# A change to a kernel

A Trainium2 kernel in raw Bass. Each change is traced through the code before it is run; then its result is given, and at the end why.

## The inputs

The reference program's inputs, by name, type and shape:

~~~text
L0_attn_x: float32 [4, 512, 256]
L0_attn_Wqkv: float32 [256, 768]
L0_attn_bqkv: float32 [768]
L0_attn_Wout: float32 [256, 256]
L0_attn_bout: float32 [256]
L0_ffn_gate_w: float32 [8, 256]
L0_ffn_gate_b: float32 [8]
L0_ffn_w1: float32 [8, 512, 256]
L0_ffn_b1: float32 [8, 512]
L0_ffn_w2: float32 [8, 256, 256]
L0_ffn_b2: float32 [8, 256]
L1_attn_Wq: float32 [256, 256]
L1_attn_bq: float32 [256]
L1_attn_Wk: float32 [128, 256]
L1_attn_bk: float32 [128]
L1_attn_Wv: float32 [128, 256]
L1_attn_bv: float32 [128]
L1_attn_Wo: float32 [256, 256]
L1_attn_bo: float32 [256]
L1_attn_rand_matrix: float32 [8, 16]
L1_ffn_W1: float32 [1024, 256]
L1_ffn_W2: float32 [256, 1024]
L1_ffn_W3: float32 [1024, 256]
~~~

## The kernel

This version passes the check below. Parts that the changes do not touch are left out, as marked.

~~~python
from contextlib import ExitStack
import numpy as np
import concourse.bass as bass
from concourse import mybir
ALU = mybir.AluOpType
ACT = mybir.ActivationFunctionType
F32 = mybir.dt.float32
F32R = mybir.dt.float32r
U32 = mybir.dt.uint32
I32 = mybir.dt.int32
AX_X = mybir.AxisListType.X
P = 128
BATCH, SEQ, D = 4, 512, 256
TOKENS = BATCH * SEQ
TILES = TOKENS // P
BATCH_P = P // BATCH
BT = SEQ // P
KC = D // P
EPS = 1e-5
E, I = 8, 256
IC = I // P
HID = 1024
HC = HID // P
H, HD = 16, 16
HALF = HD // 2
HKV = 8
MASK = -10000.0
SK = 64
NB = 2 * -(-((2 * TOKENS + E * (P - 1)) // P) // 2)
PAIRS = NB // 2
REAL = 2 * TOKENS
LO_ROW = 32
ROUND_P = 1.5 * 2.0 ** 23 * P
REC_W1 = KC * 2 * I
REC_W2 = IC * D
REC = REC_W1 + REC_W2 + 2 * IC
def f32(ap):
    return ap.bitcast(F32)
# ... lines 39 to 53 stand in the diff
        s = lambda n: sem(f"{tag}_{n}")
        self.stats_done = s("stats_done")
        self.var_done = s("var_done")
        self.eps_done = s("eps_done")
        self.rstd_done = s("rstd_done")
        self.xn_done = s("xn_done")
        self.turned = s("turned")
        self.hi_done = s("hi_done")
        self.lo_done = s("lo_done")
    def xn(self):
        return self.g.xn if self.rows is None else self.rows
    def slot(self, b):
        return b % self.slots if isinstance(b, int) else 0
    def stats(self, dve, b, x_block):
        nc, g, q = self.nc, self.g, self.slot(b)
        for i in range(BT):
            last = nc.vector.bn_stats(g.bn6[:, q, i, :], x_block(i))
        last.then_inc(self.stats_done, 1)
        dve.wait_ge(self.stats_done, 1)
        dve.wait_ge(self.stats_done, b + 1)
        for i in range(BT):
            last = nc.vector.bn_aggr(g.bn2[:, q, i, :], g.bn6[:, q, i, :])
        last.then_inc(self.var_done, 1)
    def stats_of_tile(self, b, i, x_block):
        self.nc.vector.bn_stats(self.g.bn6[:, self.slot(b), i, :], x_block(i)).then_inc(self.stats_done, 1)
    def variance(self, dve, b, stats_done):
        nc, g, q = self.nc, self.g, self.slot(b)
        dve.wait_ge(self.stats_done, stats_done)
        for i in range(BT):
            last = nc.vector.bn_aggr(g.bn2[:, q, i, :], g.bn6[:, q, i, :])
        last.then_inc(self.var_done, 1)
    def normalise_tiles(self, b, tiles, x_block):
        nc, g, q = self.nc, self.g, self.slot(b)
        for i in tiles:
            last = nc.vector.tensor_scalar(self.xn()[:, q, i, :], x_block(i), g.bn2[:, q, i, 0:1],
                                           g.rstd[:, q, i:i + 1], ALU.subtract, ALU.mult)
        return last
# ... lines 91 to 98 left out
    def normalise(self, dve, b, x_block):
# ... lines 100 to 103 left out
        for i in range(BT):
            last = nc.vector.tensor_scalar(self.xn()[:, q, i, :], x_block(i), g.bn2[:, q, i, 0:1],
                                           g.rstd[:, q, i:i + 1], ALU.subtract, ALU.mult)
# ... lines 107 to 121 left out
    def low(self, dve, b, banks, xt_hi, xt_lo):
        dve.wait_ge(self.hi_done, b + 1)
        self.nc.vector.tensor_tensor(xt_lo, self.g.ps[:, banks:banks + KC, :], f32(xt_hi),
                                     ALU.subtract).then_inc(self.lo_done, 1)
# ... lines 126 to 179 left out
def program(nc, ins, out):
    with ExitStack() as ctx:
        sb = lambda n, shape, dt=F32: ctx.enter_context(nc.sbuf_tensor(n, shape, dt))
        sem = lambda n: ctx.enter_context(nc.semaphore(n))
        g = Shared()
        g.ps = ctx.enter_context(nc.psum_tensor("ps", [P, 8, 512], F32))
# ... lines 186 to 221 left out
        upper = lambda c, n, shape: [c.enter_context(nc.sbuf_tensor(f"{n}{q}", shape, F32R, side="right"))
# ... lines 223 to 228 left out
        g.w1 = upper(ctx, "w1_", [P, KC, HID])
# ... lines 230 to 242 left out
        ctx.enter_context(nc.sbuf_tensor("w_space", [P, one], F32, side="right"))
        g.lqkv = upper(ctx, "lqkv", [P, KC, 2 * D])
        g.lout = upper(ctx, "lout", [P, KC, D])
# ... lines 246 to 275 left out
class Region:
    def __init__(self, nc, ctx, name, size):
# ... lines 278 to 280 left out
        ctx.enter_context(nc.sbuf_tensor(name, [P, size // 4], F32))
# ... lines 282 to 318 left out
def experts_stage(nc, g, ins, which, x_dram, f):
    with ExitStack() as ctx:
        tag = f"moe{which}"
        sb = lambda n, shape, dt=F32: ctx.enter_context(nc.sbuf_tensor(f"{tag}_{n}", shape, dt))
        sem = Semaphores(nc, ctx, tag)
# ... lines 324 to 340 left out
        b1_row = sb("b1_row", [P, 2 * IC * P], F32R)
        b2_row = sb("b2_row", [P, D], F32R)
        AHEAD = 3
        xs = sb("xs", [P, AHEAD, 2, D])
        units = Region(nc, ctx, f"{tag}_units", 20480)
        b1_src = units("b1_src", [P, 2 * IC, P])
        b1_hi = units("b1_hi", [P, 2 * IC * P], F32R)
        b2_src = units("b2_src", [P, D])
        b2_hi = units("b2_hi", [P, D], F32R)
        units.again()
        sig = units("sig", [P, 2, IC, P])
        y = units("y", [P, 2, 2, IC, P])
        yb = [units(f"yb{q}", [P, 2, 2, IC, P], F32R) for q in range(2)]
        made = units("made", [P, 2, 2, D])
        had_r = units("had_r", [P, 2, P], F32R)
        if which == 1:
            w3_raw = sb("w3_raw", [P, KC, HID])
        wide = Region(nc, ctx, f"{tag}_wide", 16384)
        g.xn = wide("xn", [P, BATCH, BT, D])
        wide.again()
        slot_row = wide("slot_row", [P, 2 * TILES, P], F32R)
        wide.again()
        part = [wide(f"part{q}", [P, HC, D], F32R) for q in range(2)]
        narrow = Region(nc, ctx, f"{tag}_narrow", 16384)
        xt = [narrow(f"xt{q}", [P, 2, KC, SEQ], F32R) for q in range(2)]
        narrow.again()
        pick = narrow("pick", [P, 2, TILES, E])
        total = narrow("total", [P, E, TILES])
        ahead = narrow("ahead", [P, E, TILES])
        place = narrow("place", [P, E, TILES])
        spot = narrow("spot", [P, 2, TILES, E])
        past = narrow("past", [P, NB, E])
        slot_is = narrow("slot_is", [P, 2 * TILES, NB])
        slot_token = narrow("slot_token", [P, 2 * TILES, NB], F32R)
        index_f = narrow("index_f", [P, 6, NB])
        narrow.again()
# ... lines 377 to 399 stand in the diff
        sig_done, gate_done, y_done, y_turned = sem("sig_done"), sem("gate_done"), sem("y_done"), sem("y_turned")
        yhi_done, ylo_done, o_ready, out_done = sem("yhi_done"), sem("ylo_done"), sem("o_ready"), sem("out_done")
        if which == 0:
            norm = Norm(nc, sem, g, "norm", BATCH)
            choice = Choice(nc, sem, g, norm, lambda q, b: xt[q][:, b % 2, :, :], across, 2)
        split = lambda t, name: [(t[0][:, k, :], t[1][:, k, :], ins[name][:, k, :]) for k in range(KC)]
        flat = lambda ap: ap.rearrange("p a n -> p (a n)")
        if which == 0:
            jobs = split(g.wqkv, "wqkv") + split(g.wout, "wout")
        else:
            jobs = [(flat(had_r[:, :, :]), later[:, 0:2 * P], flat(ins["had"]))]
# ... lines 411 to 424 stand in the diff
            if which == 0:
                for b in range(BATCH):
                    sp.dma_start(g.x[:, b * BT:(b + 1) * BT, :], x_dram[:, b * BT:(b + 1) * BT, :]) \
                        .then_inc(x_here[b], 16)
                    if b == 0:
                        sp.dma_start(g.ident[:, :], ins["ident"]).then_inc(consts, 16)
            def record(e):
                to = f32(w[1 if e < E - LOADED else 0][:, e, :])
                sp.dma_start(to, ins["moe"][e][:, 0:REC_W1 + REC_W2]).then_inc(rec_here[e], 16)
            def stored_low(e):
                sp.dma_start(f32(w[1][:, e, :]), g.low_dram[e - E // 2]).then_inc(low_here[e], 16)
            def biases():
                sp.wait_ge(zeroed, 1)
                for r in (0, LO_ROW):
                    sp.dma_start(b2_src[r:r + E, :], ins["b2"]).then_inc(b2_here, 16)
                sp.dma_start(b1_all[:, :, :], ins["moe"].rearrange("e p n -> p e n")[:, :, REC_W1 + REC_W2:REC]) \
                    .then_inc(b1_here, 16)
            if which == 0:
                sp.dma_start(g.gate_w[:, :, :], ins["gate_w"]).then_inc(small_here, 16)
                sp.dma_start(g.gate_b[:, :], ins["gate_b"].rearrange("(a e) -> a e", a=1).partition_broadcast(P)) \
                    .then_inc(small_here, 16)
                sp.dma_start(g.iota[:, :], ins["iota"]).then_inc(small_here, 16)
                biases()
                for e in range(E // 2):
                    record(e)
                for b in range(BATCH):
                    sp.wait_ge(norm.xn_done, b + 1)
                    sp.dma_start(by_tiles(g.xn_dram[:, :], b), g.xn[:, b, :, :]).then_inc(xn_stored, 16)
                    record(E // 2 + b)
            else:
                record(0)
                record(1)
                biases()
                for e in range(2, E):
                    record(e)
                for e in range(E - LOADED, E):
                    stored_low(e)
                sp.wait_ge(rows_out, 1)
                sp.dma_start(g.route_dram, route_rows[:, :]).then_inc(rows_stored, 16)
                sp.wait_ge(rows_stored, 16)
                sp.dma_start(route_back[:, :, :], g.route_dram.rearrange("(r t) p -> r (t p)", r=2)
                             .rearrange("r (p a) -> p r a", a=TILES)).then_inc(route_here, 16)
            sp.wait_ge(owner_done, 1)
            for j, (hi, _, source) in enumerate(jobs):
# ... lines 469 to 472 left out
                if which == 0 and j == len(jobs) - 1:
                    sp.wait_ge(lo_split, E)
                    for e in range(E // 2, E):
                        sp.wait_ge(x_turned, len(jobs) + 4 + 2 * (e - E // 2))
                        sp.dma_start(g.low_dram[e - E // 2], f32(w[1][:, e, :])).then_inc(low_stored, 16)
# ... lines 478 to 481 left out
            if which == 1:
                sp.dma_start(w3_raw[:, :, :], ins["w3"]).then_inc(w3_here, 16)
            for s in range(2):
                sp.wait_ge(scattered[s], 16 * PAIRS)
            if which == 0:
                sp.wait_ge(low_stored, 16 * (E // 2))
# ... lines 488 to 496 left out
        @block.gpsimd
        def _(pool):
            if which == 0:
                constants(nc, pool, g, pool_const)
            nc.gpsimd.memset(b1_src[:, :, :], 0.0)
            nc.gpsimd.memset(b2_src[:, :], 0.0).then_inc(zeroed, 1)
            pool.wait_ge(zeroed, 1)
# ... lines 504 to 510 left out
            if which == 0:
                pool.wait_ge(xn_stored, 16 * BATCH)
# ... lines 513 to 535 left out
        @block.tensor
        def _(pe):
# ... lines 538 to 542 left out
            if which == 0:
                pe.wait_ge(consts, 16)
                norm.turn(pe, 0, 4)
                norm.turn(pe, 1, 6)
                pe.wait_ge(gate_split, 2)
# ... lines 548 to 551 left out
                pe.wait_ge(both_done, 1)
# ... lines 553 to 573 left out
            if which == 1:
                turn_biases()
                pe.wait_ge(route_done, 2)
                nc.tensor.transpose(g.ps[0:2 * TILES, 7, 0:P], route[:, :, :].rearrange("p r t -> p (r t)"),
                                    g.ident[:, :]).then_inc(route_turned, 1)
# ... lines 579 to 582 left out
            if which == 1:
                pe.wait_ge(lo_split, E - LOADED)
                spin(nc, g, 4, 6)
            pe.wait_ge(hi_split, E)
            pe.wait_ge(lo_split, E - LOADED)
            if which == 1:
                for e in range(E - LOADED, E):
                    pe.wait_ge(low_here[e], 16)
# ... lines 591 to 651 left out
            if which == 1:
# ... lines 653 to 663 left out
                last.then_inc(mixed, 1)
                f.first_norm.turn(pe, 0, 0)
        @block.scalar
        def _(act):
            def high(e):
                act.wait_ge(rec_here[e], 16)
                raw = w[1 if e < E - LOADED else 0]
                nc.scalar.activation(w[0][:, e, :], f32(raw[:, e, :]), ACT.Copy).then_inc(hi_split, 1)
# ... lines 672 to 675 left out
            def high_biases():
                act.wait_ge(b2_here, 32)
# ... lines 678 to 703 left out
            else:
# ... lines 705 to 708 left out
                act.wait_ge(route_turned, 1)
                nc.scalar.activation(route_rows[:, :], g.ps[0:2 * TILES, 7, 0:P], ACT.Copy, scale=0.5) \
                    .then_inc(rows_out, 1)
# ... lines 712 to 747 left out
            if which == 1:
                act.wait_ge(w3_here, 16)
                act.wait_ge(later_lo, len(jobs))
                act.wait_ge(y_done, PAIRS)
                nc.scalar.activation(g.w3[0][:, :, :], w3_raw[:, :, :], ACT.Copy).then_inc(w3_hi, 1)
                act.wait_ge(mixed, 1)
                nc.scalar.activation(flat(g.w2[0][:, :, :]), flat(g.ps[:, 4:8, :]), ACT.Copy, scale=HID ** -0.5) \
                    .then_inc(w2_hi, 1)
                f.first_norm.high(act, 0, 0, f.xt[0][:, 0, :, :])
        @block.vector
        def _(dve):
# ... lines 759 to 764 left out
            def low_weights(e):
                dve.wait_ge(hi_split, e + 1)
                nc.vector.tensor_tensor(w[1][:, e, :], f32(w[1][:, e, :]), f32(w[0][:, e, :]), ALU.subtract) \
                    .then_inc(lo_split, 1)
            def choose(b):
                choice.choose(dve, b, b % 2)
            def gate_parts():
                dve.wait_ge(small_here, 48)
                nc.vector.tensor_copy(g.gate_r[:, :, 0, :], g.gate_w[:, :, :]).then_inc(gate_split, 1)
                dve.wait_ge(consts, 16)
                nc.vector.tensor_tensor(g.both[:, :], g.ident[0:2 * E, 0:E], g.ident[0:2 * E, E:2 * E],
                                        ALU.add).then_inc(both_done, 1)
                dve.wait_ge(gate_split, 1)
                nc.vector.tensor_tensor(g.gate_r[:, :, 1, :], g.gate_w[:, :, :], f32(g.gate_r[:, :, 0, :]),
                                        ALU.subtract).then_inc(gate_split, 1)
# ... lines 780 to 810 left out
            nc.vector.tensor_tensor(margin[:, :], g.top[:, :, 1], g.top[:, :, 0], ALU.subtract).then_inc(margin_done, 1)
# ... lines 812 to 835 left out
            nc.vector.tensor_tensor(flat_of(ahead), flat_of(total), in_tile, ALU.subtract).then_inc(routed, 1)
            dve.wait_ge(routed, 5)
            nc.vector.tensor_scalar(padded, padded, ROUND_P, None, ALU.subtract).then_inc(routed, 1)
# ... lines 839 to 844 left out
            nc.vector.tensor_tensor(starts, ends, padded, ALU.subtract).then_inc(routed, 1)
            dve.wait_ge(routed, 10)
            nc.vector.tensor_tensor(starts, starts, ahead[:, :, 0], ALU.subtract).then_inc(routed, 1)
# ... lines 848 to 862 left out
            nc.vector.tensor_scalar(pos[:, 1, :], pos[:, 1, :], ROUND_P, None, ALU.subtract).then_inc(routed, 1)
            dve.wait_ge(routed, 16)
            nc.vector.tensor_tensor(pos[:, 2, :], pos[:, 0, :], pos[:, 1, :], ALU.subtract)
# ... lines 866 to 871 left out
            if which == 0:
                dve.wait_ge(xn_stored, 16 * BATCH)
# ... lines 874 to 910 left out
            def low_x(j):
                dve.wait_ge(xhi_done, j + 1)
                nc.vector.tensor_tensor(xb[1][:, j % 2, :, :, :].rearrange("p i k s -> p (i k s)"), x_bank(j),
                                        f32(xb[0][:, j % 2, :, :, :]).rearrange("p i k s -> p (i k s)"),
                                        ALU.subtract).then_inc(xlo_done, 1)
# ... lines 916 to 927 left out
            def low_y(j):
                dve.wait_ge(yhi_done, j + 1)
                nc.vector.tensor_tensor(yb[1][:, j % 2, :, :, :].rearrange("p i c s -> p (i c s)"), Y_BANK,
                                        f32(yb[0][:, j % 2, :, :, :]).rearrange("p i c s -> p (i c s)"),
                                        ALU.subtract).then_inc(ylo_done, 1)
            def low_later(j):
                dve.wait_ge(later_hi, j + 1)
                hi, lo, _ = jobs[j]
                nc.vector.tensor_tensor(lo, later[:, 0:hi.shape[1]], f32(hi), ALU.subtract).then_inc(later_lo, 1)
# ... lines 937 to 950 left out
            if which == 1:
                dve.wait_ge(w3_hi, 1)
                nc.vector.tensor_tensor(g.w3[1][:, :, :], w3_raw[:, :, :], f32(g.w3[0][:, :, :]), ALU.subtract)
                for b in range(BATCH):
                    dve.wait_ge(x_here[b], 16)
                dve.wait_ge(route_here, 16)
# ... lines 957 to 964 left out
                dve.wait_ge(w2_hi, 1)
def attention_stage(nc, g, ins):
    with ExitStack() as ctx:
        sb = lambda n, shape, dt=F32: ctx.enter_context(nc.sbuf_tensor(f"att_{n}", shape, dt))
        sem = Semaphores(nc, ctx, "att")
        early = Region(nc, ctx, "att_early", 2 * 3 * D * 4 + BATCH * 2 * BT * D * 4)
# ... lines 971 to 975 left out
        turns = Region(nc, ctx, "att_turns", 8192)
# ... lines 977 to 997 left out
        consts, zeroed, ready, cleared = sem("consts"), sem("zeroed"), sem("ready"), sem("cleared")
        b_hi_done, b_row_done = sem("b_hi_done"), sem("b_row_done")
        bv_hi_done, bv_lo_done, bv_ps, bout_done = sem("bv_hi_done"), sem("bv_lo_done"), sem("bv_ps"), sem("bout_done")
        combined = sem("combined")
        xn_done, xt_ps, xhi_done, xlo_done = sem("xn_done"), sem("xt_ps"), sem("xhi_done"), sem("xlo_done")
        qk_ps, qk_out, v_ps, v_out = sem("qk_ps"), sem("qk_out"), sem("v_ps"), sem("v_out")
        a_done, b_done, rot_done, hi_done, lo_done = (
            sem("a_done"), sem("b_done"), sem("rot_done"), sem("hi_done"), sem("lo_done"))
        q_ps, q_out, k_ps, k_out = sem("q_ps"), sem("q_out"), sem("k_ps"), sem("k_out")
        shift_here = [sem(f"shift_here{q}") for q in range(2)]
        s_ps, max_done, st_ps, exp_done, causal = sem("s_ps"), sem("max_done"), sem("st_ps"), sem("exp_done"), sem("causal")
        pv_done, sum_out, sum_turned, inv_done, context_done = (
            sem("pv_done"), sem("sum_out"), sem("sum_turned"), sem("inv_done"), sem("context_done"))
        ct_ps, chi_done, clo_done, out_ps, x_biased, x_added = (
            sem("ct_ps"), sem("chi_done"), sem("clo_done"), sem("out_ps"), sem("x_biased"), sem("x_added"))
        x_stored = sem("x_stored")
        xn_stored = [sem(f"xn_stored{b}") for b in range(BATCH)]
        norm = Norm(nc, sem, g, "norm", BATCH)
        after = Norm(nc, sem, g, "after", 2)
        choice = Choice(nc, sem, g, after, lambda q, b: xt[q][:, :, :], qk[0:2 * E, :, :], 2)
        STEPS = 3
        WIDTH = (H // 2) * STEPS
        ALL = BATCH * WIDTH
        LAG = 7
        SCORES = ((0, 1), (2,), (3,))
        SHIFTED = ((0,), (1,), (2, 3))
        PAIR = H // 2
        CARRY = 2
        part = lambda j: sum((BT - a) * P for a in range(j))
        LAST = BATCH - 1
        AFTER = ((5, LAST * WIDTH + 1), (5, LAST * WIDTH + 7), (5, None), (2, None))
        bank_of = lambda m: AFTER[m][0]
        PIECES_OF = {2 * WIDTH + 3: (0, (0, 1)), 2 * WIDTH + 4: (0, (2,)), 2 * WIDTH + 6: (0, (3,)),
                     2 * WIDTH + 10: (0, (BT,)), 2 * WIDTH + 21: (0, (BT + 2,)), 2 * WIDTH + 22: (0, (BT + 3,)),
                     3 * WIDTH + 1: (1, (0, 1)), 3 * WIDTH + 2: (1, (2, 3)), 3 * WIDTH + 3: (1, (BT,)),
                     3 * WIDTH + 5: (1, (BT + 2,)), 3 * WIDTH + 6: (1, (BT + 3,)),
                     ALL + 1: (2, range(BT + 1)), ALL + 3: (2, (BT + 2, BT + 3))}
        RSTD_AT = {2 * WIDTH + 11: 0, 3 * WIDTH + 4: 1, ALL + 2: 2}
# ... lines 1036 to 1042 stand in the diff
            sp.dma_start(rope_c[:, :, :], ins["rope_c"]).then_inc(consts, 16)
            sp.dma_start(rope_s[:, :, :], ins["rope_s"]).then_inc(consts, 16)
            sp.dma_start(mask[:, :], ins["mask"]).then_inc(consts, 16)
            sp.dma_start(bout[:, :], row(ins["bout"]).partition_broadcast(P)).then_inc(consts, 16)
            for k in range(KC):
                sp.dma_start(b_v[:, k:k + 1], ins["bqkv"][2 * D + k * P:2 * D + (k + 1) * P]
                             .rearrange("(p a) -> p a", a=1)).then_inc(consts, 16)
            sp.wait_ge(zeroed, 1)
            for r in (0, LO_ROW):
                sp.dma_start(b_src[r:r + 1, :], row(ins["bqkv"])).then_inc(consts, 16)
            load_back(sp, g, 1)
            for b in range(2, BATCH):
                sp.wait_ge(g.back_here[b - 2], 32)
                load_back(sp, g, b)
            def place_shift(w):
                sp.wait_ge(q_out, w + CARRY + 1)
                for a in range(2):
                    at = 64 * a + 3 * HD
                    sp.dma_start(f32(qt[at:at + 1, w % 4, :]), f32(qt[at + 1:at + 2, (w + CARRY) % 4, :])) \
                        .then_inc(shift_here[w % 2], 16)
            def store_x(b):
                sp.wait_ge(x_added, 2 * b + 2)
                sp.dma_start(by_tiles(g.turned_dram[0], b), g.x[:, b * BT:(b + 1) * BT, :]).then_inc(x_stored, 16)
            def store_xn(b):
                sp.wait_ge(after.xn_done, b + 1)
                sp.dma_start(by_tiles(g.xn_dram[:, :], b), g.xn[:, b % 2, :, :]).then_inc(xn_stored[b], 16)
            for w in range(BATCH * PAIR):
                place_shift(w)
            for b in range(2, BATCH):
                store_x(b)
                store_xn(b)
            sp.wait_ge(x_stored, 16 * BATCH)
            for b in range(BATCH):
                sp.wait_ge(xn_stored[b], 16)
        CONSTS = 16 * 8
        @block.gpsimd
        def _(pool):
            nc.gpsimd.memset(b_src[:, :], 0.0).then_inc(zeroed, 1)
# ... lines 1081 to 1086 left out
            pool.wait_ge(consts, CONSTS)
# ... lines 1088 to 1105 left out
            def low(n):
# ... lines 1107 to 1109 left out
                for s, (stack, hi, lo) in enumerate(((q_stack, 0, 1), (k_stack, 0, 2))):
                    last = nc.gpsimd.tensor_tensor(stack[:, b % 2, i, :, lo * HD:(lo + 1) * HD], halves[:, s, :, :],
                                                   f32(stack[:, b % 2, i, :, hi * HD:(hi + 1) * HD]), ALU.subtract)
                last.then_inc(lo_done, 1)
            def keep_causal(t):
                w, step = t // STEPS, t % STEPS
                pool.wait_ge(exp_done, 2 * t + 2)
                for j in SHIFTED[step]:
                    block = probs[:, w % 3, :, part(j):part(j) + P]
                    last = nc.gpsimd.affine_select(block, block, [[0, 2], [1, P]], ALU.is_ge, 0.0, base=0,
# ... lines 1120 to 1154 left out
        @block.tensor
# ... lines 1156 to 1455 left out
        @block.scalar
        def _(act):
# ... lines 1458 to 1494 left out
            def store_xn(b):
                act.wait_ge(after.xn_done, b + 1)
                nc.scalar.dma_start(by_tiles(g.xn_dram[:, :], b), g.xn[:, b % 2, :, :]).then_inc(xn_stored[b], 16)
# ... lines 1498 to 1525 left out
            act.wait_ge(consts, CONSTS)
# ... lines 1527 to 1598 left out
        @block.vector
        def _(dve):
            tiles = lambda b: (lambda i: g.x[:, b * BT + i, :])
            def normalise(b):
# ... lines 1603 to 1605 left out
                for i in range(BT):
                    last = nc.vector.tensor_scalar(xn[:, i, :], g.x[:, b * BT + i, :], g.bn2[:, b, i, 0:1],
                                                   g.rstd[:, b, i:i + 1], ALU.subtract, ALU.mult)
                last.then_inc(xn_done, 1)
            def low_x(b, k, bank):
                dve.wait_ge(xhi_done, 2 * b + k + 1)
                nc.vector.tensor_tensor(xt[1][:, k, :], g.ps[:, bank, :], f32(xt[0][:, k, :]), ALU.subtract) \
# ... lines 1613 to 1667 left out
            def low_context(b, k, bank):
                dve.wait_ge(chi_done, 2 * b + k + 1)
                nc.vector.tensor_tensor(ct[1][:, k, :], g.ps[:, bank, :], f32(ct[0][:, k, :]), ALU.subtract) \
# ... lines 1671 to 1676 left out
            def may_overwrite(m):
# ... lines 1678 to 1681 left out
                else:
                    dve.wait_ge(xn_stored[m - 2], 16)
# ... lines 1684 to 1737 left out
            nc.vector.tensor_tensor(ct[1][:, :, 0:P], b_v[:, :].unsqueeze(2).to_broadcast([P, KC, P]),
                                    f32(ct[0][:, :, 0:P]), ALU.subtract).then_inc(bv_lo_done, 1)
# ... lines 1740 to 1815 left out
                for m in at_step(t, 4):
                    choice.choose(dve, m, bank_of(m) + 1)
                for m in at_step(t, 1):
                    after.low(dve, m, bank_of(m), xt[0][:, :, :], xt[1][:, :, :])
                if t - 1 in GROUP_TURNS:
                    normalise_group(*GROUP_TURNS[t - 1])
                elif t == ALL + 7:
                    low_context(LAST, 0, 4)
            normalise_group(3, 0)
            after.low(dve, 2, bank_of(2), xt[0][:, :, :], xt[1][:, :, :])
            low_context(LAST, 1, 4)
            for half in range(2):
                add(LAST, half, 2 + half)
                dve.wait_ge(x_added, 2 * LAST + half + 1)
                for piece in (2 * half, 2 * half + 1):
                    after.stats_of_tile(LAST, piece, tiles(LAST))
            after.variance(dve, LAST, BT * BATCH)
            choice.choose(dve, 2, bank_of(2) + 1)
            dve.wait_ge(after.rstd_done, BATCH)
            may_overwrite(LAST)
            after.normalise_tiles(LAST, range(BT), tiles(LAST)).then_inc(after.xn_done, 1)
            after.low(dve, LAST, bank_of(LAST), xt[0][:, :, :], xt[1][:, :, :])
            choice.choose(dve, LAST, bank_of(LAST) + 1)
def hadamard_stage(nc, g, ins, which, out, stored, f):
    with ExitStack() as ctx:
        tag = f"had{which}"
        sb = lambda n, shape, dt=F32: ctx.enter_context(nc.sbuf_tensor(f"{tag}_{n}", shape, dt))
        sem = Semaphores(nc, ctx, tag)
        g.xn, xt = f.xn, f.xt
        if which == 0:
            assert nc.sbuf_base <= f.base + 42 * 1024
            sb("back_space", [P, (f.base + 90 * 1024 - nc.sbuf_base) // 4])
        sig = sb("sig", [P, 2, SEQ])
        gated = sb("gated", [P, 2, SEQ])
        y = sb("y", [P, 2, SEQ])
        yhi = sb("yhi", [P, 4, SEQ], F32R)
# ... lines 1852 to 1858 stand in the diff
        yhi_done, ylo_done, second_done, x_added = sem("yhi_done"), sem("ylo_done"), sem("second_done"), sem("x_added")
        norm = f.first_norm if which == 0 else f.next_norm
        BLOCKS = P // HD
        UNITS = HC * BATCH
        LATE = {(0, 3): (2, 0), (0, 5): (2, 1), (0, 7): (3, 0), (1, 3): (3, 1)}
# ... lines 1864 to 1870 stand in the diff
                for raw, name in zip(raws, ("lqkv", "lout")):
                    sp.dma_start(raw[:, :, :], ins[name]).then_inc(raw_here, 16)
                sp.dma_start(f.rope[0][:, :, :], ins["rope_c16"]).then_inc(rope_here, 16)
                sp.dma_start(f.rope[1][:, :, :], ins["rope_s16"]).then_inc(rope_here, 16)
                sp.dma_start(f.bias[:, :], ins["lbias"].rearrange("(c p) -> p c", p=P),
                             allow_slow_non_contiguous=True).then_inc(bias_here, 16)
                sp.dma_start(f.bout[:, :], ins["lbout"].rearrange("(a n) -> a n", a=1).partition_broadcast(P)) \
                    .then_inc(bias_here, 16)
                sp.wait_ge(zeroed, 1)
                for n in range(BLOCKS):
                    to = slice(n * HALF, (n + 1) * HALF)
                    sp.dma_start(f.rand_blocks[n * HD:(n + 1) * HD, 0, to], ins["rand"]).then_inc(blocks_here, 16)
                    sp.dma_start(f.rand_blocks[n * HD:n * HD + HALF, 1, to], ins["rand"][HALF:HD, :]) \
                        .then_inc(blocks_here, 16)
                    sp.dma_start(f.rand_blocks[n * HD + HALF:(n + 1) * HD, 1, to], ins["rand"][0:HALF, :]) \
                        .then_inc(blocks_here, 16)
                sp.wait_ge(bias_here, 16 * 2)
            if which == 1:
                rows = out.rearrange("b s d -> (b s) d")
                for m in range(BATCH):
                    sp.wait_ge(x_added, m + 1)
                    tiles = slice(m * BT, (m + 1) * BT)
                    for b in range(BATCH):
                        sp.dma_start(by_heads(rows, b)[:, tiles, :], g.x[b * BATCH_P:(b + 1) * BATCH_P, tiles, :]) \
                            .then_inc(stored, 16)
                sp.wait_ge(stored, 16 * BATCH * BATCH)
        @block.gpsimd
        def _(pool):
            if which == 1:
                for b in range(1, BATCH):
                    norm.rstd(pool, b)
            if which == 0:
                nc.gpsimd.memset(f.rand_blocks[:, :, :], 0.0).then_inc(zeroed, 1)
                nc.gpsimd.iota(f.between[:, 0, :], [[HD, BLOCKS]], base=0, channel_multiplier=-1,
                               allow_small_or_imprecise_dtypes=True).then_inc(ones_done, 1)
                pool.wait_ge(ones_done, 1)
                nc.gpsimd.tensor_scalar(f.between[:, 1, :], f.between[:, 0, :], 0.0, None, ALU.is_le)
                nc.gpsimd.tensor_scalar(f.head_ones[:, :], f.between[:, 0, :], -float(HD), None, ALU.is_gt) \
                    .then_inc(ones_done, 1)
                pool.wait_ge(ones_done, 2)
                nc.gpsimd.tensor_tensor(f.head_ones[:, :], f.head_ones[:, :], f.between[:, 1, :], ALU.mult)
                norm.rstd(pool, 1)
                pool.wait_ge(blocks_here, 16 * 3 * BLOCKS)
                nc.gpsimd.tensor_scalar(f.rand_blocks[:, 1, :], f.rand_blocks[:, 1, :], -1.0, None, ALU.mult)
                norm.rstd(pool, 2)
                norm.rstd(pool, 3)
# ... lines 1917 to 1923 stand in the diff
                if b >= 2:
                    pe.wait_ge(x_added, b - 1)
                norm.turn(pe, b, pair(b))
            def first(n):
                b, c = n // HC, n % HC
                if n >= 2:
                    pe.wait_ge(y_done, n - 1)
                if c == 0:
                    pe.wait_ge(norm.lo_done, b + 1)
                for half, w in enumerate((g.w1, g.w3)):
                    for k in range(KC):
                        for q, (a, low) in enumerate(((0, 0), (0, 1), (1, 0))):
                            last = nc.tensor.matmul(g.ps[:, bank(n, half), :], w[a][:, k, c * P:(c + 1) * P],
                                                    xt[low][:, b % 2, k, :], start=(k == 0 and q == 0),
                                                    stop=(k == KC - 1 and q == 2))
                last.then_inc(both_ps, 1)
            def second(n):
                b, c = n // HC, n % HC
                if n == 0 and which == 0:
                    pe.wait_ge(f.w2_low, 1)
                pe.wait_ge(ylo_done, n + 1)
                for i in range(BT):
                    o = g.ps[:, pair(b) + i // 2, (i % 2) * D:(i % 2 + 1) * D]
                    at = slice(i * P, (i + 1) * P)
                    for q, (a, w) in enumerate(((yhi, 0), (yhi, 1), (ylo, 0))):
                        last = nc.tensor.matmul(o, a[:, n % 4, at], g.w2[w][:, c, :],
                                                start=(c == 0 and q == 0 and i % 2 == 0),
                                                stop=(c == HC - 1 and q == 2), skip_group_check=True)
                last.then_inc(second_done, 1)
            def turn_ahead():
                pe.wait_ge(x_added, BATCH - 1)
                f.norm.turn(pe, 0, pair(BATCH))
            def turn_tables():
                pe.wait_ge(f.widened, 1)
                pe.wait_ge(f.norm.lo_done, 1)
                for q in range(2):
# ... lines 1960 to 1976 left out
        @block.scalar
        def _(act):
# ... lines 1979 to 1989 left out
            for n in range(UNITS):
# ... lines 1991 to 1994 left out
                if which == 0 and n == UNITS - HC:
                    act.wait_ge(raw_here, 32)
                    for raw, w in zip(raws, (g.lqkv, g.lout)):
                        nc.scalar.activation(w[0][:, :, :], raw[:, :, :], ACT.Copy).then_inc(raw_hi, 1)
# ... lines 1999 to 2013 left out
        @block.vector
        def _(dve):
# ... lines 2016 to 2027 left out
            def low(n):
                dve.wait_ge(yhi_done, n + 1)
                nc.vector.tensor_tensor(ylo[:, n % 4, :], y[:, n % 2, :], f32(yhi[:, n % 4, :]), ALU.subtract) \
# ... lines 2031 to 2039 left out
            if which == 0:
                nc.vector.scalar_tensor_tensor(
                    out=g.w2[1][:, :, :].rearrange("p a n -> p (a n)"),
                    in0=g.ps[:, 4:8, :].rearrange("p a n -> p (a n)"), scalar=HID ** -0.5,
                    in1=f32(g.w2[0][:, :, :]).rearrange("p a n -> p (a n)"), op0=ALU.mult, op1=ALU.subtract) \
# ... lines 2045 to 2076 left out
def features_stage(nc, g, ins, f):
# ... lines 2078 to 2087 left out
    with ExitStack() as ctx:
        sb = lambda n, shape, dt=F32: ctx.enter_context(nc.sbuf_tensor(f"fea_{n}", shape, dt))
        sem = Semaphores(nc, ctx, "fea")
        g.xn, xt = f.xn, f.xt
        bias, bout = f.bias, f.bout
        rope, rope_wide, table, head_ones, rand_blocks = f.rope, f.rope_wide, f.table, f.head_ones, f.rand_blocks
        parts = Region(nc, ctx, "fea_parts", 24576)
        part_c = parts("part_c", [P, 2, QK, SEQ])
        part_s = parts("part_s", [P, 2, QK, SEQ])
        parts.again()
        ct = [parts(f"ct{q}", [P, 2, KC, SEQ], F32R) for q in range(2)]
        squares = sb("squares", [P, QK, SEQ])
        norm2 = sb("norm2", [P, 4, QKH])
        inv_norm = sb("inv_norm", [P, 4, QKH])
        turns = sb("turns", [P, 2, QKH, HALF])
        whole = sb("whole", [P, 2, QKH, HALF])
        rest = sb("rest", [P, 2, QKH, HALF])
        apart = sb("apart", [P, 3, HKV, H, HALF])
        sums = sb("sums", [P, 2, HKV, H])
        v = sb("v", [P, 8, HKV, HD])
        v_turned = rope_wide[:, 0, :, :, :].rearrange("p t h d -> p (t h d)")
        wv_prod = sb("wv_prod", [P, 2, HKV, H, HD])
        context = sb("context", [P, H, TILES, HD])
        widened, tables_ps, tables_done = f.widened, f.tables_ps, f.tables_done
        proj_ps, roped, squared = sem("proj_ps"), sem("roped"), sem("squared")
        tile_ps, clamped, inv_done = sem("tile_ps"), sem("clamped"), sem("inv_done")
        v_ps, v_biased, v_back, v_out = sem("v_ps"), sem("v_biased"), sem("v_back"), sem("v_out")
        turns_done, whole_done, rest_done = sem("turns_done"), sem("whole_done"), sem("rest_done")
        apart_done, sin_done, sin2_done = sem("apart_done"), sem("sin_done"), sem("sin2_done")
        summed, shifted, prod_done, ctx_ps, ctx_out = sem("summed"), sem("shifted"), sem("prod_done"), sem("ctx_ps"), sem("ctx_out")
        x_stored, x_turned, x_biased, x_added = sem("x_stored"), sem("x_turned"), sem("x_biased"), sem("x_added")
        ctx_turned, ctx_hi, ctx_lo, out_ps = sem("ctx_turned"), sem("ctx_hi"), sem("ctx_lo"), sem("out_ps")
        norm, next_norm = f.norm, f.next_norm
        x_tile = lambda it: (lambda i: g.x[:, it * BT + i, :])
        x_block = lambda it: g.x[:, it * BT:(it + 1) * BT, :]
        is_tile = lambda t: 0 <= t < TILES
        STEPS = range(-LEAD, TILES + 3)
        def front(s):
            n = s + LEAD
            return (n // BT, n % BT) if n // BT < GROUPS else (None, None)
# ... lines 2128 to 2134 stand in the diff
            sp.wait_ge(norm.xn_done, GROUPS)
            sp.wait_ge(x_stored, 16)
            for b in range(BATCH):
                sp.dma_start(g.x[b * BATCH_P:(b + 1) * BATCH_P, :, :], by_heads(g.turned_dram[1], b)) \
                    .then_inc(x_turned, 16)
        @block.gpsimd
        def _(pool):
            def inverse(t):
                pool.wait_ge(clamped, t + 1)
                if t >= 4:
                    pool.wait_ge(turns_done, t - 3)
                nc.gpsimd.tensor_tensor(inv_norm[:, t % 4, :], norm2[:, t % 4, :], g.neg_half[:, 0:QKH], ALU.pow) \
                    .then_inc(inv_done, 1)
            def differences(t):
                pool.wait_ge(rest_done, t + 1)
                if t >= 3:
                    pool.wait_ge(summed, t - 2)
                nc.gpsimd.tensor_tensor(
                    apart[:, t % 3, :, :, :],
                    rest[:, t % 2, 0:H, :].unsqueeze(1).to_broadcast([P, HKV, H, HALF]),
                    rest[:, t % 2, H:QKH, :].unsqueeze(2).to_broadcast([P, HKV, H, HALF]),
                    ALU.subtract).then_inc(apart_done, 1)
            for s in STEPS:
                gr, a = front(s)
                if is_tile(s + 3):
                    inverse(s + 3)
                if is_tile(s + 2):
                    differences(s + 2)
                if a == 0 and gr:
                    norm.rstd(pool, gr)
            pool.wait_ge(x_turned, 16 * BATCH)
            pool.wait_ge(prod_done, TILES)
            for it in range(BATCH):
                nc.gpsimd.tensor_tensor(x_block(it), x_block(it), bout[:, :].unsqueeze(1).to_broadcast([P, BT, D]),
                                        ALU.add).then_inc(x_biased, 1)
            next_norm.rstd(pool, 0)
        @block.tensor
# ... lines 2172 to 2278 left out
        @block.scalar
# ... lines 2280 to 2358 left out
        @block.vector
        def _(dve):
# ... lines 2361 to 2383 left out
            def wholes(t):
# ... lines 2385 to 2387 left out
                nc.vector.tensor_scalar(whole[:, t % 2, :, :], turns[:, t % 2, :, :], ROUND, ROUND,
                                        ALU.add, ALU.subtract).then_inc(whole_done, 1)
            def rests(t):
# ... lines 2391 to 2393 left out
                nc.vector.tensor_tensor(rest[:, t % 2, :, :], turns[:, t % 2, :, :], whole[:, t % 2, :, :],
                                        ALU.subtract).then_inc(rest_done, 1)
# ... lines 2396 to 2401 left out
            def shift(t):
                dve.wait_ge(summed, t + 1)
                flat = sums[:, t % 2, :, :].rearrange("p k h -> p (k h)")
                nc.vector.tensor_scalar(flat, flat, HALF / 2.0, None, ALU.subtract).then_inc(shifted, 1)
# ... lines 2406 to 2446 left out
            for it in range(BATCH):
                dve.wait_ge(ctx_hi, it + 1)
                nc.vector.tensor_tensor(ct[1][:, it % 2, :, :], g.ps[:, 2 * (it % 2):2 * (it % 2) + KC, :],
                                        f32(ct[0][:, it % 2, :, :]), ALU.subtract).then_inc(ctx_lo, 1)
# ... lines 2451 to 2459 left out
def _laid_out(a):
# ... lines 2461 to 2466 left out
    while had.shape[0] < P:
        had = np.block([[had, had], [had, -had]])
# ... lines 2469 to 2506 left out
~~~

## The check

Each version is built for the chip and then run in the instruction-level simulator with its race detector on. The run must end, and the outputs must be finite and agree with the reference within bounds. A version can fail by a data race, a semaphore race, a deadlock, NaN or inf, wrong values, a read of memory that it has not written, or a refusal by the build. The simulator fills memory that was never written with NaN and refuses most reads of bytes that still belong to an earlier tile.

## Change 1, to the kernel above

~~~diff
--- before.py
+++ after.py
@@ -39,15 +39,18 @@
 class Shared:
     pass
 class Semaphores:
+    finished = []
     def __init__(self, nc, ctx, tag):
         self.nc, self.tag, self.held = nc, tag, []
-        ctx.callback(self.clear)
+        ctx.callback(self.hand_on)
     def __call__(self, name):
         self.held.append(self.nc.alloc_semaphore(name=f"{self.tag}_{name}"))
         return self.held[-1]
-    def clear(self):
-        self.nc.clear_and_free_semaphores(self.held)
-        self.nc.all_engine_barrier()
+    def hand_on(self):
+        Semaphores.finished.append(self.held)
+    def clear_finished(self):
+        while Semaphores.finished:
+            self.nc.clear_and_free_semaphores(Semaphores.finished.pop())
 class Norm:
     def __init__(self, nc, sem, g, tag, slots, rows=None):
         self.nc, self.g, self.slots, self.rows = nc, g, slots, rows
@@ -377,23 +380,28 @@
         xb = [narrow(f"xb{q}", [P, 2, 2, KC, P], F32R) for q in range(2)]
         gated = narrow("gated", [P, 2, 2, IC, P])
         later = narrow("later", [P, HID])
-        consts, small_here, b2_here = sem("consts"), sem("small_here"), sem("b2_here")
+        b2_here = sem("b2_here")
+        if which == 0:
+            consts, small_here, xn_stored, pool_const = sem("consts"), sem("small_here"), sem("xn_stored"), sem("pool_const")
         x_here = [sem(f"x_here{b}") for b in range(BATCH)]
         rec_here = [sem(f"rec_here{e}") for e in range(E)]
-        low_here = [sem(f"low_here{e}") for e in range(E)]
-        low_stored = sem("low_stored")
+        if which == 1:
+            low_here = [sem(f"low_here{e}") for e in range(E)]
+        if which == 0:
+            low_stored = sem("low_stored")
         LOADED = E // 2 if which == 1 else 0
         b1_here, b1_filled = sem("b1_here"), sem("b1_filled")
-        pool_const, hi_split, lo_split, zeroed = sem("pool_const"), sem("hi_split"), sem("lo_split"), sem("zeroed")
-        gate_split, both_done = sem("gate_split"), sem("both_done")
-        route_turned, rows_out, rows_stored, route_here = (
-            sem("route_turned"), sem("rows_out"), sem("rows_stored"), sem("route_here"))
+        hi_split, lo_split, zeroed = sem("hi_split"), sem("lo_split"), sem("zeroed")
+        if which == 0:
+            gate_split, both_done = sem("gate_split"), sem("both_done")
+        if which == 1:
+            route_turned, rows_out, rows_stored, route_here = (
+                sem("route_turned"), sem("rows_out"), sem("rows_stored"), sem("route_here"))
         routed, margin_done, route_done, chosen_done = (
             sem("routed"), sem("margin_done"), sem("route_done"), sem("chosen_done"))
         ranked, spread, tokens_ps, index_done, owner_done = (
             sem("ranked"), sem("spread"), sem("tokens_ps"), sem("index_done"), sem("owner_done"))
         b1_turned, b_hi, b_row = sem("b1_turned"), sem("b_hi"), sem("b_row")
-        xn_stored = sem("xn_stored")
         gathered = [sem(f"gathered{s}") for s in range(AHEAD)]
         scattered = [sem(f"scattered{s}") for s in range(2)]
         x_turned, xhi_done, xlo_done, h_ready = sem("x_turned"), sem("xhi_done"), sem("xlo_done"), sem("h_ready")
@@ -411,14 +419,16 @@
             for at in (slice(0, HC // 2), slice(HC // 2, HC)):
                 jobs.append((flat(part[0][:, at, :]), flat(part[1][:, at, :]), flat(ins["w2"][:, at, :])))
             jobs += split(g.w1, "w1")
-        w3_here, w3_hi, mixed, w2_hi = sem("w3_here"), sem("w3_hi"), sem("mixed"), sem("w2_hi")
+        if which == 1:
+            w3_here, w3_hi, mixed, w2_hi = sem("w3_here"), sem("w3_hi"), sem("mixed"), sem("w2_hi")
         later_here, later_hi, later_lo = sem("later_here"), sem("later_hi"), sem("later_lo")
         h_bank = lambda j, i: g.ps[:, 2 * (j % 2) + i, :]
         h_part = lambda j, half: g.ps[:, 2 * (j % 2):2 * (j % 2) + 2, :].rearrange(
             "p i (c h f) -> p i c h f", c=IC, h=2)[:, :, :, half, :]
         x_bank = lambda j: g.ps[:, 4 + j % 2, :]
         Y_BANK, O_BANK = g.ps[:, 6, :], g.ps[:, 7, :]
-        block = ctx.enter_context(nc.Block())
+        sem.clear_finished()
+        block = ctx.enter_context(nc.Block(no_gpsimd_drain=True))
         x_block = x_of(g)
         @block.sync
         def _(sp):
@@ -1036,7 +1046,8 @@
         GROUP_TURNS = {ALL + 2: (0, 4), ALL + 4: (1, 4), ALL + 7: (2, 1)}
         def at_step(t, offset):
             return [m for m, (_, begin) in enumerate(AFTER) if begin is not None and t == begin + offset]
-        block = ctx.enter_context(nc.Block())
+        sem.clear_finished()
+        block = ctx.enter_context(nc.Block(no_gpsimd_drain=True))
         @block.sync
         def _(sp):
             row = lambda ap: ap.rearrange("(a n) -> a n", a=1)
@@ -1852,7 +1863,7 @@
         ylo = sb("ylo", [P, 4, SEQ], F32R)
         if which == 0:
             raws = [sb("lqkv_raw", [P, KC, 2 * D]), sb("lout_raw", [P, KC, D])]
-        raw_here, raw_hi = sem("raw_here"), sem("raw_hi")
+        raw_here, raw_hi, raw_low = sem("raw_here"), sem("raw_hi"), sem("raw_low")
         rope_here, bias_here, blocks_here = sem("rope_here"), sem("bias_here"), sem("blocks_here")
         zeroed, ones_done = sem("zeroed"), sem("ones_done")
         both_ps, sig_done, gate_done, y_done = sem("both_ps"), sem("sig_done"), sem("gate_done"), sem("y_done")
@@ -1864,7 +1875,8 @@
         x_block = x_of(g)
         bank = lambda n, half: 2 * (n % 2) + half
         pair = lambda b: 4 + 2 * (b % 2)
-        block = ctx.enter_context(nc.Block())
+        sem.clear_finished()
+        block = ctx.enter_context(nc.Block(no_gpsimd_drain=True))
         @block.sync
         def _(sp):
             if which == 0:
@@ -1917,7 +1929,9 @@
                 f.norm.rstd(pool, 0)
                 for n, (raw, w) in enumerate(zip(raws, (g.lqkv, g.lout))):
                     pool.wait_ge(raw_hi, n + 1)
-                    nc.gpsimd.tensor_tensor(w[1][:, :, :], raw[:, :, :], f32(w[0][:, :, :]), ALU.subtract)
+                    nc.gpsimd.tensor_tensor(w[1][:, :, :], raw[:, :, :], f32(w[0][:, :, :]), ALU.subtract) \
+                        .then_inc(raw_low, 1)
+                pool.wait_ge(raw_low, 2)
         @block.tensor
         def _(pe):
             def turn(b):
@@ -2128,7 +2142,8 @@
         def values_of(s):
             n = s + LEAD - BT
             return (n // BT, n % BT) if 0 <= n // BT < GROUPS else (None, None)
-        block = ctx.enter_context(nc.Block())
+        sem.clear_finished()
+        block = ctx.enter_context(nc.Block(no_gpsimd_drain=True))
         @block.sync
         def _(sp):
             sp.dma_start(by_sixteens(g.turned_dram[1]), g.x[:, :, :]).then_inc(x_stored, 16)
~~~

### Trace

1. The hunks, in order.
- `Semaphores`: `clear` (clear and free, then `all_engine_barrier()`) gives way to `hand_on`, which appends `self.held` to the class list `finished`, and to `clear_finished`, which clears and frees what that list holds.
- `experts_stage` allocation: `consts`, `small_here`, `xn_stored`, `pool_const`, `low_stored`, `gate_split`, `both_done` exist for `which == 0` only; `low_here`, `route_turned`, `rows_out`, `rows_stored`, `route_here` for `which == 1` only.
- `experts_stage` before the block: `w3_here`, `w3_hi`, `mixed`, `w2_hi` for `which == 1` only; `sem.clear_finished()`; `nc.Block(no_gpsimd_drain=True)`.
- `attention_stage`: the same two lines before the block.
- `hadamard_stage`: new semaphore `raw_low`; the same two lines; the two subtracts into `g.lqkv[1]` and `g.lout[1]` increment `raw_low`, and GpSimd waits for 2.
- `features_stage`: the same two lines before the block.

2. Order of events at a stage boundary. In each stage `Semaphores(nc, ctx, tag)` registers its callback before the block is entered, so the stack exits the block first and then runs the callback. Old order: block N exit, clear of N, barrier, block N+1. New order: block N exit, allocation of the semaphores of N+1, clear of N, block N+1. The explicit barrier between clear and next block is gone.

3. Does block N+1 use a semaphore that is cleared just before it? Every `sem(...)` call of a stage stands above `sem.clear_finished()`: in `experts_stage` the last is `later_lo`, in `attention_stage` the `Norm` and `Choice` objects, in `hadamard_stage` the `x_added` line, in `features_stage` the `out_ps` line. The held ids of N are freed only inside `clear_finished`, so the ids of N+1 are different ones. The clear of N therefore touches nothing that block N+1 increments or waits on. Names shared over stages (`f.first_norm`, `f.norm`, `f.w2_low`, `f.widened`, `stored`) are allocated in lines left out.

4. Reuse one stage later. The ids of N, freed before block N+1, can go to N+2. Between the clear and their first use lies the whole of block N+1 and its exit. That exit is an ordering between stages for SBUF as well: `nc.Block(no_gpsimd_drain=True)` names a drain at the exit and removes its GpSimd part. What else the exit emits and which engine issues the clear are builder code, not printed, and the Trainium skill does not say.

5. Conditional names: is any used on the wrong side?
- `consts`: `sp.dma_start(g.ident...)`, `pe.wait_ge(consts, 16)` under `which == 0`; `dve.wait_ge(consts, 16)` in `gate_parts`, which also holds `small_here`, `gate_split`, `both_done`, whose loads are issued under `which == 0`.
- `xn_stored`: increments, `pool.wait_ge(xn_stored, 16 * BATCH)` and the VectorE wait all under `which == 0`; 4 stores give 64.
- `low_stored`: `if which == 0 and j == len(jobs) - 1` and `if which == 0`; 4 stores, wait for 16 * 4 = 64.
- `low_here`: `stored_low(e)` is called in the `else` branch for e = 4..7, waited on under `which == 1`.
- `route_*`, `rows_*`, `w3_*`, `mixed`, `w2_hi`: under `which == 1` or in the `else`. The last printed line `dve.wait_ge(w2_hi, 1)` has the indentation of the `if which == 1` body.
Every printed use sits on the side where its name is bound.

6. Semaphore count, since two stages are now live at once. The Trainium skill, "Trainium Kernel Development and Optimization", gives 256 per NeuronCore. A `Norm` takes 8.
- experts 0: b2_here 1, four new-group names 4, x_here 4, rec_here 8, low_stored 1, b1 2, splits 3, gate 2, routed group 4, ranked group 5, b group 3, gathered 3, scattered 2, x group 4, sig group 4, yhi group 4, norm 8, later 3 = 65, plus `Choice`.
- attention: 4+2+4+1+4+4+5+4+2+5+5+6+1+4 = 51, two norms 16, total 67, plus `Choice`.
- experts 1: 65 − 4 − 1 − 2 − 8 + 8 + 4 + 4 = 66.
- hadamard: 3+3+2+4+4 = 16. features: 3+3+4+3+3+5+4+4 = 29.
The largest pairs are 65 + 67 = 132 plus two `Choice` and 67 + 66 = 133 plus one, each with the program-wide ones. Either is about half of 256; the reserved share and the `Choice` count are not printed.

7. GpSimd work at the end of each block, now without the drain. Question: is every GpSimd write complete before another engine passes the exit?
- hadamard 0, last writes: n = 0 waits `raw_hi >= 1`, subtracts into `g.lqkv[1]`, `raw_low` 1; n = 1 waits `raw_hi >= 2`, subtracts into `g.lout[1]`, `raw_low` 2; `pool.wait_ge(raw_low, 2)` holds GpSimd until both are complete. The increments sit on the instructions themselves. The wait is inside `if which == 0`, so stage `which == 1` never waits on it.
- hadamard 0, earlier writes with no increment: the product into `f.head_ones` and the negation of `f.rand_blocks[:, 1, :]`, read in the features stage. The Trainium skill, "GPSIMD Engine Reference", warns that consecutive Pool instructions are no barrier between the eight cores, each core starting the next instruction when its own share is done. A core finishes its share of those two before its share of the subtracts, and an instruction completes when all eight cores are done with writes landed. The subtracts span all 128 partitions, so `raw_low >= 2` covers the earlier ones.
- hadamard 1: only `norm.rstd(pool, b)` for b = 1..3; `Norm` holds `rstd_done`, and `normalise` consumes `g.rstd`, with its waits in lines left out.
- features: the four adds increment `x_biased`; the final `next_norm.rstd(pool, 0)` writes `g.rstd` under a norm that lives on into hadamard 1. Its body is left out.

8. GpSimd in the other two stages. In experts the indirect DMAs are left out, but `sp.wait_ge(scattered[s], 16 * PAIRS)` closes the scatters: NB = 2 * ceil(((4096 + 1016) // 128 = 39) / 2) = 40, PAIRS = 20, so each semaphore must reach 320 before SP leaves the block. The memsets of `b1_src` and `b2_src` end in `zeroed`, which GpSimd and SP both wait on. In attention `low` increments `lo_done` on its last subtract; the tail of `keep_causal` and the rest of the GpSimd stream are left out.

9. Late increments against the moved clear. A clear of N must follow every increment of N. Printed DMAs have full-count waits in their block: `x_stored` 64, `xn_stored[b]` 16, `consts` 128 (4 + 2 + 2 = 8 DMAs), `raw_here` 32, `blocks_here` 16 * 3 * 8 = 384, `bias_here` 32, `x_turned` 64. `rope_here` (32) has its wait in omitted lines. The clear still comes after block N's exit, as before, so its position relative to those waits is kept; no GpSimd increment that nobody waits on appears in the printed code.

10. Weighing. No fault follows from the printed lines. Possible ones, in rank: a semaphore race if a clear is not ordered after a GpSimd increment in the omitted streams; a data race from an undrained GpSimd tail in attention or experts; a refusal over semaphore count, least likely at 132 and some. The riskiest new access is the features stage reading `g.lqkv[1]` and `g.lout[1]` after an exit without drain, closed by `pool.wait_ge(raw_low, 2)`. The forecast is a pass.

Verdict before the run: it passes the check (chance of passing: 66 in 100).

### Result

The version passed the check. It also gave the right result on a Trainium2 chip.

## Why change 1 passed

A near version failed with a data race:

~~~text
RaceCondition: Single-core race (core 0)
READ(lqkv1) without proper synchronization with prior op WRITE(lqkv1) which is Pool instruction #423, but this READ is only synchronized with Pool instructions through #422.
Prior Instruction I-13306 :  PL TensorTensor wait:S[had0_raw_hi]>=1 out=[dt.float32r@lqkv1_set:[[1024, 128], [1, 1024]]] in=[dt.float32@had0_lqkv_raw_set:[[1024, 128], [1, 1024]], dt.float32@lqkv0_set:[[1024, 128], [1, 1024]]] op=AluOpType.subtract 
[cut]
~~~

From that version to this one:

~~~diff
--- before.py
+++ after.py
@@ -1864,5 +1864,5 @@
         if which == 0:
             raws = [sb("lqkv_raw", [P, KC, 2 * D]), sb("lout_raw", [P, KC, D])]
-        raw_here, raw_hi = sem("raw_here"), sem("raw_hi")
+        raw_here, raw_hi, raw_low = sem("raw_here"), sem("raw_hi"), sem("raw_low")
         rope_here, bias_here, blocks_here = sem("rope_here"), sem("bias_here"), sem("blocks_here")
         zeroed, ones_done = sem("zeroed"), sem("ones_done")
@@ -1930,5 +1930,7 @@
                 for n, (raw, w) in enumerate(zip(raws, (g.lqkv, g.lout))):
                     pool.wait_ge(raw_hi, n + 1)
-                    nc.gpsimd.tensor_tensor(w[1][:, :, :], raw[:, :, :], f32(w[0][:, :, :]), ALU.subtract)
+                    nc.gpsimd.tensor_tensor(w[1][:, :, :], raw[:, :, :], f32(w[0][:, :, :]), ALU.subtract) \
+                        .then_inc(raw_low, 1)
+                pool.wait_ge(raw_low, 2)
         @block.tensor
         def _(pe):
~~~

With `nc.Block(no_gpsimd_drain=True)`, the exit of the `had0` block no longer covers GpSimd work still in flight. The most exposed writes are the last two of that stream, the subtracts into `g.lqkv[1]` and `g.lout[1]`, which are read after the block. In the near version they carried no increment and nothing waited on them. Its message shows this: the write of `lqkv1`, I-13306, waiting on `had0_raw_hi>=1`, is Pool instruction #423, and the read is synchronized only through #422. The reader is cut from the message; it is likely a matmul in `features_stage`.

The rule: a compute write counts as ordered for another engine's read only when a wait or an explicit drain covers its completion. The Trainium skill, "GPSIMD Engine Reference", agrees: completion gates whatever waits on the instruction's semaphore. In the original kernel the same bare subtracts were likely protected by the drain of `nc.Block()`, followed by `all_engine_barrier()`.

Here each subtract has `.then_inc(raw_low, 1)`, and `pool.wait_ge(raw_low, 2)` holds GpSimd until both are complete, before it leaves the block. The pass shows that the exit carries this order on to the reader. A version that waits for 1 only is not run.

The trace in hindsight. Step 7 decided it: it traced both subtracts to `pool.wait_ge(raw_low, 2)`, which step 10 named as closing the riskiest access; the near version's race confirms that. The numbers hold on recount; step 6's totals count printed semaphores. Step 9's "Printed DMAs have full-count waits in their block" is too wide, because `rope_here` is not the only exception: `shift_here` and `b1_here` are incremented by printed DMAs too, and no wait on either is printed. Step 4 rested on unprinted builder code, steps 5, 6, 8, 9 and the `rstd` parts of step 7 on left-out lines. For the simulator, the pass settles step 10's doubts: no clear racing an increment, no undrained GpSimd tail in attention or experts, and no refusal over semaphore count. The chip run gave the right result, which does not prove the order on every schedule.

To carry over. When a block exit is switched to `no_gpsimd_drain=True`, list the last GpSimd writes of each block that a later block reads, and check that each is covered, for instance by an increment on the instruction or on a later GpSimd compute instruction and a full-count wait inside the block.
